# A change to a kernel

A Trainium2 kernel in raw Bass for eight cores. Each change is traced through the code before it is run; then its result is given, and at the end why.

## The inputs

From the reference program:

~~~python
kernel_name = 'mk_seq_preln_d1_jaxref_4096_3ba95e'
def setup_inputs(seed: int = 0):
    np.random.seed(seed)
    _w = jnp.asarray
    def _L0_attn_setup():
        import jax, jax.numpy as jnp
        import numpy as np
        B, S, H = (1, 2048, 4096)
        NH = 32
        Q_LORA, KV_LORA = (1536, 512)
        QK_NOPE, QK_ROPE = (128, 64)
        Q_HEAD = QK_NOPE + QK_ROPE
        V_HEAD = 128
        key = jax.random.key(seed)
        ks = jax.random.split(key, 12)
        def lin(k, out_d, in_d):
            s = 1.0 / np.sqrt(in_d)
            return jax.random.uniform(k, (out_d, in_d), jnp.float32, -s, s)
        return {'hidden_size': jax.random.normal(ks[0], (B, S, H), jnp.float32), 'Wq_c': lin(ks[1], Q_LORA, H), 'bq_c': jnp.zeros((Q_LORA,), jnp.float32), 'Wq_up': lin(ks[2], NH * Q_HEAD, Q_LORA), 'bq_up': jnp.zeros((NH * Q_HEAD,), jnp.float32), 'Wkv_c': lin(ks[3], KV_LORA + QK_ROPE, H), 'bkv_c': jnp.zeros((KV_LORA + QK_ROPE,), jnp.float32), 'Wkv_up': lin(ks[4], NH * (QK_NOPE + V_HEAD), KV_LORA), 'bkv_up': jnp.zeros((NH * (QK_NOPE + V_HEAD),), jnp.float32), 'Wo': lin(ks[5], H, V_HEAD), 'bo': jnp.zeros((H,), jnp.float32)}
    _L0_attn_in = _L0_attn_setup()
    def _L0_ffn_setup():
        import jax, jax.numpy as jnp
        import numpy as np
        B_, S, D_IN, D_OUT = (4, 2048, 4096, 4096)
        N, RANK, ALPHA = (8, 16, 32)
        SCALE = ALPHA / RANK
        key = jax.random.key(seed)
        kx, ka, kb, kw, kbias = jax.random.split(key, 5)
        x = jax.random.normal(kx, (B_, S, D_IN), dtype=jnp.float32)
        lora_A = jax.random.normal(ka, (N, RANK, D_IN), dtype=jnp.float32) * (1.0 / np.sqrt(D_IN))
        lora_B = jax.random.normal(kb, (N, D_OUT, RANK), dtype=jnp.float32) * (1.0 / np.sqrt(RANK))
        W = jax.random.normal(kw, (D_OUT, D_IN), dtype=jnp.float32) * (1.0 / np.sqrt(D_IN))
        bias = jax.random.normal(kbias, (D_OUT,), dtype=jnp.float32) * 0.01
        lora_weights = jnp.full((N,), 1.0 / N, dtype=jnp.float32)
        return {'x': x, 'lora_A': lora_A, 'lora_B': lora_B, 'W': W, 'bias': bias, 'lora_weights': lora_weights}
    _L0_ffn_in = _L0_ffn_setup()
    _d = {
        "L0_attn_hidden_size": _L0_attn_in["hidden_size"],
        "L0_attn_Wq_c": _L0_attn_in["Wq_c"],
        "L0_attn_bq_c": _L0_attn_in["bq_c"],
        "L0_attn_Wq_up": _L0_attn_in["Wq_up"],
        "L0_attn_bq_up": _L0_attn_in["bq_up"],
        "L0_attn_Wkv_c": _L0_attn_in["Wkv_c"],
        "L0_attn_bkv_c": _L0_attn_in["bkv_c"],
        "L0_attn_Wkv_up": _L0_attn_in["Wkv_up"],
        "L0_attn_bkv_up": _L0_attn_in["bkv_up"],
        "L0_attn_Wo": _L0_attn_in["Wo"],
        "L0_attn_bo": _L0_attn_in["bo"],
        "L0_ffn_lora_A": _L0_ffn_in["lora_A"],
        "L0_ffn_lora_B": _L0_ffn_in["lora_B"],
        "L0_ffn_W": _L0_ffn_in["W"],
        "L0_ffn_bias": _L0_ffn_in["bias"],
        "L0_ffn_lora_weights": _L0_ffn_in["lora_weights"],
    }
    _x0 = _d["L0_attn_hidden_size"]
    _d["L0_attn_hidden_size"] = jax.random.normal(jax.random.fold_in(jax.random.key(seed), 1), (1, 8192, 4096), dtype=_x0.dtype)
    del _x0
    return _d
~~~

## The kernel

This version passes the check below. Parts that the changes do not touch are left out, as marked.

~~~python
import math
import numpy as np
import concourse.bass as bass
import concourse.mybir as mybir
from concourse.bass_utils import run_bass_kernel_spmd
from contextlib import ExitStack
F32 = mybir.dt.float32
BF16 = mybir.dt.bfloat16
AF = mybir.ActivationFunctionType
ALU = mybir.AluOpType
AX = mybir.AxisListType
NCORE = 8
S = 8192
D = 4096
TOK = 1024
NPAIR = 16
NH = 32
NST = 32
QL = 1536
QH = 192
NOPE = 128
VH = 128
ISQ = 1.0 / math.sqrt(QH)
EPS = 1e-5
NTB = 16
FORDER = (4, 0, 1, 2, 3)
ST_SUM1 = 2
ST_SUM0 = 18
ST_NEGC = 24
ST_Q = (3, 5, 7, 11, 13, 15)
def build_nc():
    nc = bass.Bass("TRN2", target_bir_lowering=False)
    d_xT = nc.dram_tensor("xT_til", [NTB, 128, 32 * 512], F32, kind="ExternalInput")
    d_wqc = nc.dram_tensor("wqc_til", [4, 128, 32 * 384], F32, kind="ExternalInput")
    d_bqc = nc.dram_tensor("bqc_t", [128, 12], F32, kind="ExternalInput")
    d_wqup = nc.dram_tensor("wqup_til", [128, NPAIR, 12 * 384], F32, kind="ExternalInput")
    d_bqup = nc.dram_tensor("bqup_t", [128, 48], F32, kind="ExternalInput")
    d_wkvc = nc.dram_tensor("wkvc_til", [128, 32 * 576], F32, kind="ExternalInput")
    d_bkvc = nc.dram_tensor("bkvc_t", [128, 5], F32, kind="ExternalInput")
    d_wkK = nc.dram_tensor("wkK_til", [128, NH, 4 * 128], F32, kind="ExternalInput")
    d_bkK = nc.dram_tensor("bkupK_t", [128, 32], F32, kind="ExternalInput")
    d_wkV = nc.dram_tensor("wkV_til", [128, NH, 4 * 128], F32, kind="ExternalInput")
    d_bkV = nc.dram_tensor("bkvV_cols", [128, 32], F32, kind="ExternalInput")
    d_woT = nc.dram_tensor("woT", [VH, D], F32, kind="ExternalInput")
    d_bo = nc.dram_tensor("bo_t", [128, 32], F32, kind="ExternalInput")
    d_wfT = nc.dram_tensor("wffn_til", [32, 128, 32 * 128], F32, kind="ExternalInput")
    d_fb = nc.dram_tensor("ffnb_t", [128, 32], F32, kind="ExternalInput")
    d_laT = nc.dram_tensor("loraA_til", [128, 32 * 128], F32, kind="ExternalInput")
    d_lbT = nc.dram_tensor("loraBT", [128, D], F32, kind="ExternalInput")
    d_lw = nc.dram_tensor("lwrep", [128, 1], F32, kind="ExternalInput")
    d_ones = nc.dram_tensor("ones_row", [1, 128], F32, kind="ExternalInput")
    d_qcF = nc.dram_tensor("qcF_dram", [2, 128, 12 * 512], BF16)
    d_out = nc.dram_tensor("outT_c", [D, TOK], F32, kind="ExternalOutput")
    with ExitStack() as ctx:
        E = ctx.enter_context
        def sb(name, shape, dt=F32):
            return E(nc.sbuf_tensor(name, shape, dt))
        def sem(name):
            return E(nc.semaphore(name))
        sb_ones = sb("sb_ones", [1, 128])
        sb_bqc = sb("sb_bqc", [128, 12])
        sb_bqup = sb("sb_bqup", [128, 48])
        sb_bkvc = sb("sb_bkvc", [128, 5])
        sb_bkK = sb("sb_bkK", [128, 32])
        sb_bkV = sb("sb_bkV", [128, 32])
        sb_lw = sb("sb_lw", [128, 1])
        sb_coef = sb("sb_coef", [128, 1])
        sb_bvsum = sb("sb_bvsum", [128, 1])
        sb_invd = sb("sb_invd", [128, 128])
        sb_neg1 = sb("sb_neg1", [128, 1], BF16)
        sb_esq = sb("sb_esq", [128, 512])
        sb_nws = sb("sb_nws", [128, 5])
        sb_nwq = sb("sb_nwq", [128, 12])
        sb_invd_bf = sb("sb_invd_bf", [128, 128], BF16)
        sb_bo = sb("sb_bo", [128, 32])
# ... lines 76 to 87 left out
        AR_N = 51456
        OS_BASE = AR_N - 1536
        arena = sb("arena", [128, AR_N])
        class Carver:
            def __init__(self, base=0, limit=AR_N):
                self.off = base
                self.limit = limit
            def take(self, nfree, dtype):
                ef32 = nfree if dtype == F32 else (nfree + 1) // 2
                ef32 = (ef32 + 15) & ~15
                assert self.off + ef32 <= self.limit
                ap = arena[:, self.off:self.off + ef32]
                self.off += ef32
                if dtype == BF16:
                    ap = ap.bitcast(BF16)[:, 0:nfree]
                return ap
        ps = E(nc.psum_tensor("ps", [128, 4096], F32))
        def bank(b):
            return ps[:, b * 512:(b + 1) * 512]
        B = Carver()
        b_kvn = [B.take(S, BF16) for _ in range(4)]
        b_rope = B.take(S // 2, BF16)
        AB = B.off
        A = Carver(AB)
# ... lines 112 to 121 left out
        def a_wq(buf, dc):
            o = 2048 + 3072 * buf + (dc % 8) * 384
            return b_kvn[dc // 8][:, o:o + 384]
        B = Carver(a_x0, a_x0 + 4 * 2048)
        b_qch = B.take(12 * 512, BF16).rearrange("p (c f) -> p c f", c=12)
        b_wqup = B.take(12 * 384, BF16).rearrange("p (c f) -> p c f", c=12)
        b_Qn = [B.take(TOK, BF16) for _ in range(2)]
        b_Qr = [B.take(TOK, BF16) for _ in range(2)]
        b_wkK = [B.take(4 * 128, BF16).rearrange("p (c f) -> p c f", c=4)]
        b_wkV = [B.take(4 * 128, BF16).rearrange("p (c f) -> p c f", c=4)]
        B = Carver(AB, a_x0)
        b_K = [B.take(S, BF16) for _ in range(2)]
        b_Qn.append(B.take(TOK, BF16))
        b_Qr.append(B.take(TOK, BF16))
        B = Carver(a_x0 + 4 * 2048, OS_BASE)
        b_V = [B.take(S, BF16) for _ in range(2)]
# ... lines 138 to 145 left out
        C = Carver(0, 16384)
# ... lines 147 to 149 left out
        C = Carver(AB, AB + 4096)
        c_wf = [C.take(32 * 128, BF16).rearrange("p (c f) -> p c f", c=32) for _ in range(2)]
        C = Carver(a_x0, a_x0 + 3072 + 2304)
        c_xE = [C.take(TOK, F32) for _ in range(3)]
        c_woT = C.take(D, BF16)
        C = Carver(a_x0 + 8192, a_x0 + 8192 + 4096)
        c_xV = [C.take(TOK, F32) for _ in range(4)]
        C = Carver(a_x0 + 8192, a_x0 + 8192 + 4096)
        c_wf += [C.take(32 * 128, BF16).rearrange("p (c f) -> p c f", c=32) for _ in range(2)]
        C = Carver(16384, AB)
        c_lb = C.take(D, BF16)
        C = Carver(AB + 4096, a_x0)
        c_x2b = [C.take(TOK, BF16) for _ in range(8)]
        C = Carver(a_x0 + 3072 + 2304, a_x0 + 8192)
        c_m = C.take(TOK, F32)
        c_rs = C.take(TOK, F32)
        C = Carver(a_x0 + 8192 + 4096, OS_BASE)
# ... lines 167 to 174 left out
        def c_xT(i):
            return c_xV[i] if i < 4 else c_xE[i - 4] if i < 7 else c_ring[(i - 7) % 6]
        s_const = sem("s_const")
        s_xc = [sem(f"s_xc{i}") for i in range(8)]
# ... lines 179 to 182 left out
        s_qch = [sem("s_qch0"), sem("s_qch1")]
        s_qdup = sem("s_qdup")
        s_wkK = [sem("s_wkK0"), sem("s_wkK1")]
        s_wkV = [sem("s_wkV0"), sem("s_wkV1")]
# ... lines 187 to 216 left out
        nc_mm = sem("nc_mm")
        sc_mm = sem("sc_mm")
        pv_mm = sem("pv_mm")
        sum_mm = sem("sum_mm")
# ... lines 221 to 228 left out
        v_bvsum = sem("v_bvsum")
        q_ev = sem("q_ev")
        up_ev = sem("up_ev")
        os_zero = sem("os_zero")
        rope_mx = sem("rope_mx")
# ... lines 234 to 242 left out
        p_exp = sem("p_exp")
# ... lines 244 to 267 left out
        def kv_bank(tb, k):
            f = FORDER[k]
            return bank(f if f < 4 else 4 + 3 * (tb % 2))
        def ev_kv(tb, k):
            return (tb * 5 if tb < 2 else 24 + tb * 5) + k + 1
        def ev_q(j):
            return 10 + j + 1
        def xc(tb, c):
            n = tb * 4 + c
            return n % 8, 16 * (n // 8 + 1)
        def wait_phase_a(e):
            e.wait_ge(ev_fin, ev_kv(NTB - 1, 4))
            e.wait_ge(kv_mm, 5 * NTB)
            e.wait_ge(rope_lo, NTB)
            for i in range(2):
                e.wait_ge(s_rdup[i], 16 * NTB // 2)
            for i in range(2):
                e.wait_ge(s_qcst[i], 16 * 12)
        def wait_phase_b(e):
            e.wait_ge(os_bf, 1)
            e.wait_ge(pv_mm, NH * NST)
            e.wait_ge(p_exp, NH * NST * 2)
            e.wait_ge(up_ev, NH * 32)
        def wait_block_14(e):
            e.wait_ge(kv_mm, 5 * 15)
            e.wait_ge(sq_add, 16 * 15)
        def qev(p, g):
            return 8 * p + 4 * (g // 3) + (1, 2, 4)[g % 3]
        def up_bank(u):
            return bank(u % 4) if u < 32 else bank(6)
# ... lines 298 to 307 left out
        def wait_bank8(e, use):
            i = order8.index(use)
            if i == 0:
                return
            last = order8[i - 1]
            if last[0] == "q":
                e.wait_ge(q_ev, qev(last[1], last[2]))
            elif last[0] == "negc":
                e.wait_ge(negc, last[1] + 1)
            else:
                e.wait_ge(rcp, last[1] + 1)
        def sync_prog(y):
            for dst, src in [(sb_bo, d_bo), (sb_fb, d_fb), (sb_ones, d_ones), (sb_bqc, d_bqc),
# ... lines 321 to 323 left out
            def dup_rope(tb):
                y.wait_ge(ev_fin, ev_kv(tb, 0))
                y.dma_start(out=b_rope[64:128, tb * 256:tb * 256 + 256], in_=a_rst[tb % 2][0:64, :]).then_inc(s_rdup[tb % 2], 16)
            dup_rope(0)
            dup_rope(1)
# ... lines 329 to 333 left out
            for tb in range(2, NTB - 1):
                dup_rope(tb)
            def load_qch(p, half):
                y.dma_start(out=b_qch, in_=bass.AP(d_qcF, half * (128 * 12 * 512),
                                                   [[12 * 512, 128], [512, 12], [1, 512]])).then_inc(s_qch[half], 16)
            def dup_q_rope(p, half):
                y.wait_ge(q_ev, qev(p, 3 * half + 2))
                cols = slice(half * 512, half * 512 + 512)
                q0, q1 = b_Qr[2 * p % 3], b_Qr[(2 * p + 1) % 3]
                y.dma_start(out=q0[64:128, cols], in_=q0[0:64, cols]).then_inc(s_qdup, 16)
                y.dma_start(out=q1[0:64, cols], in_=q1[64:128, cols]).then_inc(s_qdup, 16)
            wait_block_14(y)
            for i in range(2):
# ... lines 347 to 357 left out
            def load_xT(i):
                slot = i if i < 7 else 7 + (i - 7) % 6
                y.dma_start(out=c_xT(i).rearrange("p (a b) -> p a b", a=2),
                            in_=bass.AP(d_xT, (i % 32) * 512, [[32 * 512, 128], [128 * 32 * 512, 2], [1, 512]])
                            ).then_inc(s_xT[slot], 16)
            y.wait_ge(pv_mm, NST * (NH - 1))
            y.wait_ge(q_mm, 6 * NPAIR)
            y.wait_ge(up_mm, 32 * NH)
            for i in range(13):
                load_xT(i)
            for i in range(13, 64):
                if i - 6 < 32:
                    y.wait_ge(x2_ev, i - 6 + 1)
                else:
                    y.wait_ge(fr_ev, 2 * (i - 6 - 32 + 1))
                load_xT(i)
            for i in range(4):
                y.wait_ge(s_out[i], 16 * 16)
        def gpsimd_prog(g):
            g.memset(a_w[:, :, 576:577], 1.0).then_inc(w1_set, 1)
            def load_x(n):
                g.dma_start(out=a_x[n % 8].rearrange("p c f -> p (c f)"),
                            in_=bass.AP(d_xT, (n // 4) * (128 * 32 * 512) + (n % 4) * 4096, [[32 * 512, 128], [1, 4096]])
                            ).then_inc(s_xc[n % 8], 16)
            def load_wq(pas):
                for l in range(4):
                    o = 2048 + 3072 * (pas % 2)
                    g.dma_start(out=b_kvn[l][:, o:o + 3072],
                                in_=bass.AP(d_wqc, pas * (128 * 32 * 384) + l * 3072, [[32 * 384, 128], [1, 3072]])
                                ).then_inc(s_wqc[pas % 2], 16)
# ... lines 388 to 398 left out
            for n in range(8, 4 * NTB):
# ... lines 400 to 402 left out
                elif m // 4 < 2:
                    g.wait_ge(qc_mm, 21 + 3 * (m // 4))
                else:
                    g.wait_ge(kv_mm, (m // 4 + 1) * 5)
                load_x(n)
            def load_wk(h):
                g.dma_start(out=b_wkK[h % 2], in_=bass.AP(d_wkK, h * 512, [[NH * 512, 128], [128, 4], [1, 128]])).then_inc(s_wkK[h % 2], 16)
                g.dma_start(out=b_wkV[h % 2], in_=bass.AP(d_wkV, h * 512, [[NH * 512, 128], [128, 4], [1, 128]])).then_inc(s_wkV[h % 2], 16)
            def load_wqup(p):
                g.dma_start(out=b_wqup, in_=bass.AP(d_wqup, p * (12 * 384), [[NPAIR * 12 * 384, 128], [384, 12], [1, 384]])).then_inc(s_wqup, 16)
# ... lines 413 to 416 left out
            for h in range(NH):
# ... lines 418 to 427 left out
                g.tensor_reduce(sb_km[:, :], sb_kmax[:, :], AX.C, ALU.max).then_inc(g_k, 1)
                if h % 2 == 0 and h // 2 + 1 < NPAIR:
                    g.wait_ge(q_mm, 6 * (h // 2 + 1))
                    load_wqup(h // 2 + 1)
            def load_wf(o):
                g.dma_start(out=c_wf[o % 4].rearrange("p c f -> p (c f)"),
                            in_=bass.AP(d_wfT, o * (128 * 32 * 128), [[32 * 128, 128], [1, 32 * 128]])).then_inc(s_wf[o % 4], 16)
            g.wait_ge(q_mm, 6 * NPAIR)
            g.wait_ge(up_mm, 32 * NH)
            g.wait_ge(sc_mm, 2 * NST * (NH - 1))
            g.dma_start(out=c_woT, in_=d_woT.ap()).then_inc(s_wo, 16)
            g.dma_start(out=c_la.rearrange("p c f -> p (c f)"), in_=d_laT.ap()).then_inc(s_la, 16)
            load_wf(0)
            load_wf(1)
            g.wait_ge(sc_mm, 2 * NST * NH)
            g.dma_start(out=c_lb, in_=d_lbT.ap()).then_inc(s_lb, 16)
            g.wait_ge(x2_ev, 4)
# ... lines 445 to 449 left out
        def scalar_prog(s):
            def squares(tb, i0, i1):
                for i in range(i0, i1):
                    slot, val = xc(tb, i // 4)
                    if i % 4 == 0:
                        s.wait_ge(s_xc[slot], val)
                    if i >= 2:
                        s.wait_ge(sq_add, tb * 16 + max(i - 2, 1))
                    elif tb > 0:
                        s.wait_ge(sq_add, (tb - 1) * 16 + 14 + i)
                    d = i % 4
                    s.activation(a_sq[i % 2], a_x[slot][:, 2 * d:2 * d + 2, :].rearrange("p c f -> p (c f)"),
                                 AF.Square).then_inc(sq_rdy, 1)
            def copy_row(tb):
                s.wait_ge(kv_mm, tb * 5 + 1)
                if tb >= 2:
                    s.wait_ge(ev1, ev_kv(tb - 2, 4) if tb >= 4 else ev_q(23))
                s.copy(a_m[tb % 2][64:65, :], kv_bank(tb, 0)[64:65, :]).then_inc(row_cp, 1)
            def copy_mean(tb):
                s.wait_ge(sb_mm, tb + 1)
                if tb >= 2:
                    s.wait_ge(ev2, ev_kv(tb - 2, 4) if tb >= 4 else ev_q(23))
                s.activation(a_rs[tb % 2], bank(5), AF.Square).then_inc(m2_cp1, 1)
                s.copy(a_m[tb % 2], bank(5)).then_inc(m_cp, 1)
            def root_rs(tb):
                s.wait_ge(var_r, tb + 1)
                s.activation(a_rs[tb % 2], a_rs[tb % 2], AF.Sqrt).then_inc(std_r, 1)
            def finish_kv(tb, k):
                f = FORDER[k]
                n = ev_kv(tb, k)
                s.wait_ge(ev2, n)
                cols = slice(tb * 512, tb * 512 + 512)
                if f == 4:
                    t = a_t[(n - 1) % 2][0:64, :].rearrange("p (j e k) -> p j e k", e=2, k=128)
                    s.activation(b_rope[0:64, tb * 256:tb * 256 + 256].rearrange("p (j k) -> p j k", k=128), t[:, :, 0, :],
                                 AF.Identity, bias=sb_bkvc[0:64, 4:5]).then_inc(rope_lo, 1)
                    if tb >= 2:
                        s.wait_ge(s_rdup[tb % 2], 16 * (tb // 2))
                    s.activation(a_rst[tb % 2][0:64, :].rearrange("p (j k) -> p j k", k=128), t[:, :, 1, :],
                                 AF.Identity, bias=sb_bkvc[0:64, 4:5]).then_inc(ev_fin, 1)
                else:
                    s.activation(b_kvn[f][:, cols], a_t[(n - 1) % 2], AF.Identity,
                                 bias=sb_bkvc[:, f:f + 1]).then_inc(ev_fin, 1)
            def finish_q(j):
                n = ev_q(j)
                fg = (j // 6) * 3 + j % 3
                s.wait_ge(ev2, n)
                if j >= 2:
                    s.wait_ge(s_qcst[j % 2], 16 * (j // 2))
                s.activation(a_qcst[j % 2], a_t[(n - 1) % 2], AF.Identity, bias=sb_bqc[:, fg:fg + 1]).then_inc(ev_fin, 1)
# ... lines 500 to 502 left out
            for tb in range(NTB):
                ahead = tb != 1 and tb < NTB - 1
                if ahead:
                    squares(tb + 1, 0, 4)
                copy_mean(tb)
                root_rs(tb)
                if ahead:
                    squares(tb + 1, 4, 6)
                finish_kv(tb, 0)
                finish_kv(tb, 1)
                if ahead:
                    squares(tb + 1, 6, 10)
                finish_kv(tb, 2)
                if ahead:
                    squares(tb + 1, 10, 14)
                finish_kv(tb, 3)
                if ahead:
                    squares(tb + 1, 14, 16)
                    copy_row(tb + 1)
                finish_kv(tb, 4)
                if tb == 1:
                    for j in range(24):
                        finish_q(j)
                    squares(2, 0, 16)
                    copy_row(2)
            wait_phase_a(s)
            def evict_up(u):
                h, i = u // 32, u % 32
                s.wait_ge(up_mm, u + 1)
                if i < 16:
                    if i == 0 and h >= 2:
                        s.wait_ge(sc_mm, 2 * NST * (h - 1))
                    s.activation(b_K[h % 2][:, i * 512:i * 512 + 512], up_bank(u), AF.Identity,
                                 bias=sb_bkK[:, h:h + 1]).then_inc(up_ev, 1)
                else:
                    if i == 16 and h >= 2:
                        s.wait_ge(pv_mm, NST * (h - 1))
                    s.copy(b_V[h % 2][:, (i - 16) * 512:(i - 16) * 512 + 512], up_bank(u)).then_inc(up_ev, 1)
            for u in range(32):
                evict_up(u)
            for h in range(NH):
                s.wait_ge(negc, h + 1)
                for st in range(NST):
                    n = h * NST + st
                    if n >= 3:
                        s.wait_ge(pv_mm, n - 2)
                        s.wait_ge(p_add, n - 2)
                    for half in range(2):
                        s.wait_ge(sc_mm, 2 * n + half + 1)
                        s.activation(b_P[n % 3][:, half * 1024:half * 1024 + 1024], ps[:, half * 1024:half * 1024 + 1024],
                                     AF.Exp, bias=sb_negc_col[:, h % 2:h % 2 + 1]).then_inc(p_exp, 1)
                    if h + 1 < NH:
                        evict_up((h + 1) * 32 + st)
            wait_phase_b(s)
            for dc in range(32):
                s.wait_ge(x2_ev, dc + 1)
                if dc >= 2:
                    s.wait_ge(sq2_add, max(dc - 2, 1))
                s.activation(c_sq[dc % 2], c_x2b[dc], AF.Square).then_inc(sq2_rdy, 1)
            s.wait_ge(mean_mm, 1)
            s.copy(c_m, ps[:, 0:1024]).then_inc(m2_cp, 1)
            s.wait_ge(var2, 1)
            s.activation(c_rs, c_rs, AF.Sqrt).then_inc(std2, 1)
            for i in range(64):
                s.wait_ge(fo, i + 1)
                s.dma_start(out=d_out[(i // 2) * 128:(i // 2) * 128 + 128, (i % 2) * 512:(i % 2) * 512 + 512],
                            in_=c_outs[i % 4]).then_inc(s_out[i % 4], 16)
        def vector_prog(v):
            v.wait_ge(s_const, 16 * 9)
            v.tensor_scalar(sb_coef[:, :], sb_lw[:, :], scalar1=2.0, scalar2=None, op0=ALU.mult).then_inc(v_coef, 1)
            v.reduce_sum(sb_bvsum[:, :], sb_bkV[:, :], AX.X).then_inc(v_bvsum, 1)
            v.memset(sb_invd[:, :], 1.0 / D).then_inc(a_set, 1)
            v.memset(sb_neg1[:, :], -1.0).then_inc(a_set, 1)
            v.memset(sb_onef[:, :], 1.0).then_inc(a_set, 1)
            v.memset(sb_invd_bf[:, :], 1.0 / D).then_inc(a_set, 1)
            v.tensor_tensor(sb_bres[:, :], sb_bo[:, :], sb_fb[:, :], ALU.add).then_inc(bres, 1)
            def add_squares(tb, i0, i1):
                for i in range(max(i0, 1), i1):
                    v.wait_ge(sq_rdy, tb * 16 + i + 1)
                    if i == 1:
                        if tb > 0:
                            v.wait_ge(sq_add, tb * 16)
                        v.tensor_tensor(a_acc, a_sq[0], a_sq[1], ALU.add).then_inc(sq_add, 1)
                    else:
                        v.wait_ge(sq_add, tb * 16 + i - 1)
                        v.tensor_tensor(a_acc, a_acc, a_sq[i % 2], ALU.add).then_inc(sq_add, 1)
                if i1 == 16:
                    v.wait_ge(sq_add, tb * 16 + 15)
                    if tb > 0:
                        v.wait_ge(eq_mm, tb)
                    v.tensor_tensor(sb_esq[:, :], a_acc[:, 0:512], a_acc[:, 512:1024], ALU.add).then_inc(sq_add, 1)
            def scales(tb):
                rs = a_rs[tb % 2]
                v.wait_ge(m2_cp1, tb + 1)
                v.wait_ge(eq_mm, tb + 1)
                v.scalar_tensor_tensor(rs, bank(6), EPS, rs, op0=ALU.add, op1=ALU.subtract).then_inc(var_r, 1)
                v.wait_ge(std_r, tb + 1)
                v.reciprocal(rs, rs).then_inc(rs_r, 1)
            def evict(n, rows, bk, nws, tb):
                t = a_t[(n - 1) % 2][0:rows, :]
                if n > 2:
                    v.wait_ge(ev_fin, n - 2)
                v.wait_ge(rs_r, tb + 1)
                v.wait_ge(m_cp, tb + 1)
                v.scalar_tensor_tensor(t, a_m[tb % 2][0:rows, :], nws, bk, op0=ALU.mult, op1=ALU.add).then_inc(ev1, 1)
                v.wait_ge(ev1, n)
                v.tensor_tensor(t, t, a_rs[tb % 2][0:rows, :], ALU.mult).then_inc(ev2, 1)
            def evict_kv(tb, k):
                f = FORDER[k]
                rows = 128 if f < 4 else 64
                v.wait_ge(kv_mm, tb * 5 + k + 1)
                v.wait_ge(nws_ev, 2)
                evict(ev_kv(tb, k), rows, kv_bank(tb, k)[0:rows, :], sb_nws[0:rows, f:f + 1], tb)
# ... lines 616 to 619 left out
            for tb in range(NTB):
                ahead = tb != 1 and tb < NTB - 1
                if ahead:
                    add_squares(tb + 1, 0, 4)
# ... lines 624 to 647 left out
            def evict_q(p, g):
                half, qch = g // 3, g % 3
                cols = slice(half * 512, half * 512 + 512)
                v.wait_ge(q_mm, 6 * p + g + 1)
                if p > 0:
                    v.wait_ge(q_max, p)
                if qch < 2:
                    h = 2 * p + qch
                    if h >= 3:
                        v.wait_ge(sc_mm, 2 * NST * (h - 2))
                    parts = [(b_Qn[h % 3], slice(0, 128))]
                else:
                    parts = [(b_Qr[2 * p % 3], slice(0, 64)), (b_Qr[(2 * p + 1) % 3], slice(64, 128))]
                    if p > 0:
                        v.wait_ge(sc_mm, 2 * NST * (2 * p - 1))
                n = qev(p, g) - len(parts)
                for i, (q, r) in enumerate(parts):
                    v.tensor_scalar(q[r, cols], bank(7)[r, :], scalar1=sb_bqup[r, 3 * p + qch:3 * p + qch + 1], scalar2=ISQ,
                                    op0=ALU.add, op1=ALU.mult).then_inc(q_ev, 1)
                for i, (q, r) in enumerate(parts):
                    v.wait_ge(q_ev, n + i + 1)
                    v.tensor_reduce(sb_qmx[r, g:g + 1], q[r, cols], AX.X, ALU.max, apply_absolute_value=True).then_inc(q_gmax, 1)
            def pair_max(p):
                v.wait_ge(q_gmax, 8 * p + 8)
                if p > 0:
                    v.wait_ge(g_q, p)
                v.tensor_reduce(sb_qmax[:, :], sb_qmx[:, :], AX.X, ALU.max).then_inc(q_max, 1)
            def k_tile_max(h, i):
                v.wait_ge(up_ev, 32 * h + i + 1)
                if h > 0:
                    v.wait_ge(k_max, h)
                v.tensor_reduce(sb_kmx[:, i:i + 1], b_K[h % 2][:, i * 512:i * 512 + 512], AX.X, ALU.max,
                                apply_absolute_value=True).then_inc(k_tmax, 1)
            def head_max(h):
                v.wait_ge(k_tmax, 16 * h + 16)
                v.wait_ge(rope_mx, 1)
                if h > 0:
                    v.wait_ge(g_k, h)
                v.tensor_reduce(sb_kmax[:, :], sb_kmx[:, :], AX.X, ALU.max).then_inc(k_max, 1)
            def bound(h):
                v.wait_ge(g_q, h // 2 + 1)
                v.wait_ge(g_k, h + 1)
                if h > 0:
                    v.wait_ge(nc_mm, h)
                v.tensor_tensor(sb_cqk[:, :], sb_qm[:, :], sb_km[:, :], ALU.mult).then_inc(cqk1, 1)
                v.wait_ge(cqk1, h + 1)
                v.tensor_scalar(sb_cqk[:, :], sb_cqk[:, :], scalar1=-float(QH), scalar2=-45.0,
                                op0=ALU.mult, op1=ALU.max).then_inc(cqk2, 1)
            def shift(h):
                v.wait_ge(nc_mm, h + 1)
                if h >= 2:
                    v.wait_ge(p_exp, 2 * NST * (h - 1))
                v.tensor_copy(sb_negc_col[:, h % 2:h % 2 + 1], bank(7)[:, 0:1]).then_inc(negc, 1)
            def epilogue(e):
                v.wait_ge(sum_mm, e + 1)
                v.reciprocal(b_fold, bank(7)).then_inc(rcp, 1)
                v.wait_ge(rcp, e + 1)
                v.wait_ge(pv_mm, 16 * (e + 1))
                v.tensor_tensor(b_fold, bank(4 + e % 2), b_fold, ALU.mult).then_inc(o_mul, 1)
                v.wait_ge(o_mul, e + 1)
                v.wait_ge(os_zero, 1)
                o = b_osum[:, (e % 2) * 512:(e % 2) * 512 + 512]
                if e > 1:
                    v.wait_ge(o_add, e - 1)
                v.tensor_tensor(o, o, b_fold, ALU.add).then_inc(o_add, 1)
            def row_sums(n):
                e, i = n // 16, n % 16
                pa, pb = b_P[n % 3][:, 0:1024], b_P[n % 3][:, 1024:2048]
                v.wait_ge(p_exp, 2 * n + 2)
                if i == 0:
                    if e > 0:
                        v.wait_ge(fold, e)
                    v.tensor_tensor(b_acc, pa, pb, ALU.add).then_inc(p_add, 1)
                else:
                    if i > 1:
                        v.wait_ge(acc_add, 15 * e + i - 1)
# ... lines 724 to 731 left out
            for g in range(3):
                evict_q(0, g)
            v.tensor_reduce(sb_kmx[:, 16:17], b_rope, AX.X, ALU.max, apply_absolute_value=True).then_inc(rope_mx, 1)
            for i in range(16):
                k_tile_max(0, i)
# ... lines 737 to 742 left out
            for h in range(NH):
                for st in range(NST):
                    row_sums(h * NST + st)
                    if h + 1 < NH and 1 <= st <= 16:
                        k_tile_max(h + 1, st - 1)
                    if st == ST_SUM1 and h > 0:
                        epilogue(2 * h - 1)
                    if st in ST_Q and h % 2 == 1 and h + 1 < NH:
                        evict_q((h + 1) // 2, ST_Q.index(st))
                    if st == ST_SUM0:
                        epilogue(2 * h)
                    if h + 1 < NH:
                        if st == 17:
                            head_max(h + 1)
                            if h % 2 == 1:
                                pair_max((h + 1) // 2)
                        if st == 20:
                            bound(h + 1)
                        if st == ST_NEGC:
                            shift(h + 1)
            epilogue(2 * NH - 1)
# ... lines 764 to 769 left out
            def add_squares2(dc):
                v.wait_ge(sq2_rdy, dc + 1)
                if dc == 1:
                    v.tensor_tensor(c_acc, c_sq[0], c_sq[1], ALU.add).then_inc(sq2_add, 1)
                else:
                    v.wait_ge(sq2_add, dc - 1)
                    v.tensor_tensor(c_acc, c_acc, c_sq[dc % 2], ALU.add).then_inc(sq2_add, 1)
            for dc in range(32):
                v.wait_ge(op_mm, dc + 1)
                v.wait_ge(s_xT[dc if dc < 7 else 7 + (dc - 7) % 6], 16 if dc < 7 else 16 * ((dc - 7) // 6 + 1))
                v.scalar_tensor_tensor(c_x2b[dc], ps[:, 3072:4096], sb_bo[:, dc:dc + 1], c_xT(dc),
                                       op0=ALU.add, op1=ALU.add).then_inc(x2_ev, 1)
# ... lines 782 to 789 left out
            def copy_sums(n):
                v.wait_ge(nw_mm, n + 1)
                v.tensor_copy(sb_nwf[:, n:n + 1], bank(7)[:, n:n + 1]).then_inc(nw_ev, 1)
# ... lines 793 to 801 left out
            for o in range(32):
                copy_sums(o + 1)
                for j in range(2):
                    n = 2 * o + j
                    half = slice(j * 512, j * 512 + 512)
                    if n >= 2:
                        v.wait_ge(fo, n - 1)
                    v.wait_ge(fr_mm, n + 1)
                    v.wait_ge(bres, 1)
                    v.wait_ge(s_xT[7 + (25 + o) % 6], 16 * ((25 + o) // 6 + 1))
                    v.scalar_tensor_tensor(c_t2[j], bank(6), sb_bres[:, o:o + 1], c_xT(32 + o)[:, half],
                                           op0=ALU.add, op1=ALU.add).then_inc(fr_ev, 1)
                    v.wait_ge(ff_mm, n + 1)
                    v.wait_ge(nw_ev, o + 2)
                    v.scalar_tensor_tensor(c_t1[j], c_m[:, half], sb_nwf[:, o + 1:o + 2], bank((2 * o + 4) % 6 + j),
                                           op0=ALU.mult, op1=ALU.add).then_inc(ff_a, 1)
                    v.wait_ge(ff_a, n + 1)
                    v.wait_ge(rs2, 1)
                    v.tensor_tensor(c_t1[j], c_t1[j], c_rs[:, half], ALU.mult).then_inc(ff_b, 1)
                    v.wait_ge(ff_b, n + 1)
                    v.wait_ge(fr_ev, n + 1)
# ... lines 823 to 825 left out
        def tensor_prog(t):
            def kv_chunk(tb, k, c):
                f = FORDER[k]
                rows = 128 if f < 4 else 65
                slot, val = xc(tb, c)
                if c == 0 and f == 4:
                    if tb == 1:
                        t.wait_ge(nws_ev, 2)
                    elif tb == 2:
                        t.wait_ge(nws_ev, 14)
                    elif tb > 2:
                        t.wait_ge(ev1, ev_kv(tb - 2, 0))
                elif c == 0 and tb > 0:
                    t.wait_ge(ev1, ev_q(20 + f) if tb == 2 else ev_kv(tb - 1, k))
                if k == 0:
                    t.wait_ge(s_xc[slot], val)
                    if tb == 0:
                        t.wait_ge(s_wkvc[c], 16)
                for d in range(8):
                    dc = c * 8 + d
                    mm = t.matmul(kv_bank(tb, k)[0:rows, :], a_w[:, dc, f * 128:f * 128 + rows], a_x[slot][:, d, :],
                                  start=(dc == 0), stop=(dc == 31))
                if c == 3:
                    mm.then_inc(kv_mm, 1)
                elif k == 4 and tb >= 2:
                    mm.then_inc(x_rd, 1)
            def kv_block(tb, k):
                for c in range(4):
                    kv_chunk(tb, k, c)
            def statistics(tb):
                t.wait_ge(row_cp, tb + 1)
                if tb > 0:
                    t.wait_ge(m_cp, tb)
                    t.wait_ge(m2_cp1, tb)
                t.matmul(bank(5), sb_invd[64:65, :], a_m[tb % 2][64:65, :], start=True, stop=True).then_inc(sb_mm, 1)
                t.wait_ge(sq_add, (tb + 1) * 16)
                if tb > 0:
                    t.wait_ge(var_r, tb)
                t.matmul(bank(6), sb_invd[:, :], sb_esq[:, :], start=True, stop=True).then_inc(eq_mm, 1)
            def weight_sums(bk, col, rows, chunks):
                for dc in range(32):
                    mm = t.matmul(bk[0:rows, col:col + 1], chunks(dc), sb_neg1[:, :], start=(dc == 0), stop=(dc == 31))
                return mm
            t.wait_ge(s_const, 16 * 9)
            t.wait_ge(a_set, 4)
# ... lines 871 to 874 left out
            for f in range(5):
                rows = 128 if f < 4 else 64
                mm = weight_sums(bank(7), f, rows, lambda dc: a_w[:, dc, f * 128:f * 128 + rows])
            mm.then_inc(nws_mm, 1)
            statistics(0)
            for tb in range(1, NTB):
# ... lines 881 to 885 left out
                if tb == 1:
                    for j in range(24):
# ... lines 888 to 891 left out
                        if qtb == 0:
                            t.wait_ge(nws_ev, 2 + fg)
                            weight_sums(bank(4), 8 + fg, 128, lambda dc: a_wq(pas % 2, dc)[:, fi * 128:fi * 128 + 128]).then_inc(nws_mm, 1)
                        t.wait_ge(ev1, ev_kv(1, j + 1) if j < 4 else ev_q(j - 4))
                        for dc in range(32):
                            mm = t.matmul(bank(j % 4), a_wq(pas % 2, dc)[:, fi * 128:fi * 128 + 128],
                                          a_x[qtb * 4 + dc // 8][:, dc % 8, :], start=(dc == 0), stop=(dc == 31))
                            if pas == 3 and fi == 2 and dc in (7, 15, 23):
                                mm.then_inc(x_rd, 1)
                        mm.then_inc(qc_mm, 1)
            def q_group(p, g):
                half, qch = g // 3, g % 3
                if qch == 0:
                    t.wait_ge(s_qch[half], 16 * (p + 1))
                t.wait_ge(s_wqup, 16 * (p + 1))
                wait_bank8(t, ("q", p, g))
                for ql in range(12):
                    mm = t.matmul(bank(7), b_wqup[:, ql, qch * 128:qch * 128 + 128], b_qch[:, ql, :],
                                  start=(ql == 0), stop=(ql == 11))
                mm.then_inc(q_mm, 1)
            def up_tile(u):
                h, i = u // 32, u % 32
                if i == 0:
                    t.wait_ge(s_wkK[h % 2], 16 * (h // 2 + 1))
                if i == 16:
                    t.wait_ge(s_wkV[h % 2], 16 * (h // 2 + 1))
                if u >= 32:
                    t.wait_ge(up_ev, u)
                elif u >= 4:
                    t.wait_ge(up_ev, u - 3)
                bk = up_bank(u)
                if i < 16:
                    for lat in range(4):
                        mm = t.matmul(bk, b_wkK[h % 2][:, lat, :], b_kvn[lat][:, i * 512:i * 512 + 512],
                                      start=(lat == 0), stop=(lat == 3))
                else:
                    for c in range(4):
                        k = (i - 16) * 512 + c * 128
                        for lat in range(4):
                            mm = t.matmul(bk[:, c * 128:c * 128 + 128], b_kvn[lat][:, k:k + 128], b_wkV[h % 2][:, lat, :],
                                          start=(lat == 0), stop=(lat == 3))
                mm.then_inc(up_mm, 1)
            def shift_mm(h):
                t.wait_ge(cqk2, h + 1)
                wait_bank8(t, ("negc", h))
                t.matmul(bank(7)[:, 0:1], sb_ones[:, :], sb_cqk[:, :], start=True, stop=True).then_inc(nc_mm, 1)
            def sums_mm(e):
                t.wait_ge(fold, e + 1)
                wait_bank8(t, ("sum", e))
                t.matmul(bank(7), sb_onef[:, :], b_fold, start=True, stop=True).then_inc(sum_mm, 1)
            def scores(n):
                h, st = n // NST, n % NST
                qb, i = st // 16, st % 16
                if st == 0:
                    t.wait_ge(up_ev, 32 * (h + 1))
                    t.wait_ge(q_ev, 8 * (h // 2 + 1))
                    t.wait_ge(s_qdup, 64 * (h // 2 + 1))
                q = slice(qb * 512, qb * 512 + 512)
                qn, qr, kk = b_Qn[h % 3][:, q], b_Qr[h % 3], b_K[h % 2]
                for j in range(4):
                    if n > 0 and j % 2 == 0:
                        t.wait_ge(p_exp, 2 * n - 1 + j // 2)
                    t.matmul(bank(j), kk[:, (4 * i + j) * 128:(4 * i + j) * 128 + 128], qn, start=True, stop=False)
                for j in range(2):
                    kp = slice((2 * i + j) * 128, (2 * i + j) * 128 + 128)
                    t.matmul(bank(2 * j), b_rope[0:64, kp], qr[0:64, q], start=False, stop=True, tile_position=(0, 0))
                    t.matmul(bank(2 * j + 1), b_rope[64:128, kp], qr[64:128, q], start=False, stop=True,
                             tile_position=(64, 0)).then_inc(sc_mm, 1)
            def values(n):
                h, st = n // NST, n % NST
                e, i = n // 16, st % 16
                if i == 0 and e >= 2:
                    t.wait_ge(o_mul, e - 1)
                t.wait_ge(p_exp, 2 * n + 2)
                for j in range(4):
                    mm = t.matmul(bank(4 + e % 2), b_V[h % 2][:, (4 * i + j) * 128:(4 * i + j) * 128 + 128],
                                  b_P[n % 3][:, j * 512:j * 512 + 512], start=(i == 0 and j == 0), stop=(i == 15 and j == 3))
                mm.then_inc(pv_mm, 1)
            t.wait_ge(ev1, ev_kv(NTB - 1, 0))
            for g in range(3):
                q_group(0, g)
            wait_phase_a(t)
            for u in range(16):
                up_tile(u)
            for g in range(3, 6):
                q_group(0, g)
            for u in range(16, 32):
                up_tile(u)
            shift_mm(0)
            for h in range(NH):
                for st in range(NST):
                    n = h * NST + st
                    scores(n)
                    if n > 0:
                        values(n - 1)
                    if h + 1 < NH:
                        up_tile((h + 1) * 32 + st)
                    if st == ST_SUM1 and h > 0:
                        sums_mm(2 * h - 1)
                    if st in ST_Q and h % 2 == 1 and h + 1 < NH:
                        q_group((h + 1) // 2, ST_Q.index(st))
                    if st == ST_SUM0:
                        sums_mm(2 * h)
                    if st == ST_NEGC and h + 1 < NH:
                        shift_mm(h + 1)
            values(NH * NST - 1)
            sums_mm(2 * NH - 1)
            wait_phase_b(t)
            def attention_out(dc):
                if dc > 0:
                    t.wait_ge(x2_ev, dc)
                for j in range(2):
                    mm = t.matmul(bank(6 + j), c_woT[:, dc * 128:dc * 128 + 128], b_osbf[:, j * 512:j * 512 + 512],
                                  start=True, stop=True)
                mm.then_inc(op_mm, 1)
            def use_x2(dc):
                t.wait_ge(x2_ev, dc + 1)
                for b, w, done in ((0, sb_invd_bf[:, :], mean_mm), (2, c_la[:, dc, :], la_mm), (4, c_wf[0][:, dc, :], None)):
                    for j in range(2):
                        mm = t.matmul(bank(b + j), w, c_x2b[dc][:, j * 512:j * 512 + 512], start=(dc == 0),
                                      stop=(dc == 31 and b < 4))
                    if dc == 31 and b < 4:
                        mm.then_inc(done, 1)
            t.wait_ge(s_wo, 16)
            attention_out(0)
            t.wait_ge(s_la, 16)
            t.wait_ge(s_wf[0], 16)
            for dc in range(1, 32):
                attention_out(dc)
                use_x2(dc - 1)
            use_x2(31)
            t.wait_ge(sq2_add, 31)
            for j in range(2):
                mm = t.matmul(bank(6 + j), sb_invd[:, :], c_acc[:, j * 512:j * 512 + 512], start=True, stop=True)
            mm.then_inc(eq2_mm, 1)
            def row_sums(n):
                if n == 0:
                    t.wait_ge(var2, 1)
                else:
                    t.wait_ge(nw_ev, n)
                for dc in range(32):
                    w = c_la[:, dc, :] if n == 0 else c_wf[(n - 1) % 4][:, dc, :]
                    mm = t.matmul(bank(7)[:, n:n + 1], w, sb_neg1[:, :], start=(dc == 0), stop=(dc == 31))
                mm.then_inc(nw_mm, 1)
            def residual(o, j):
                n = 2 * o + j
                if n > 0:
                    t.wait_ge(fr_ev, n)
                else:
                    t.wait_ge(var2, 1)
                t.matmul(bank(6), c_woT[:, o * 128:o * 128 + 128], b_osbf[:, j * 512:j * 512 + 512],
                         start=True, stop=True).then_inc(fr_mm, 1)
            def ffn(o):
                b = (2 * o + 4) % 6
# ... lines 1046 to 1050 left out
                for j in range(2):
                    if o >= 3:
                        t.wait_ge(ff_a, 2 * (o - 3) + j + 1)
                    for dc in range(32):
                        mm = t.matmul(bank(b + j), c_wf[o % 4][:, dc, :], c_x2b[dc][:, j * 512:j * 512 + 512],
                                      start=(dc == 0), stop=False)
                    if j == 0 and o > 1:
                        residual(o - 2, 1)
                    if j == 0 and o == 1:
                        row_sums(1)
                row_sums(o + 1)
            def lora(o):
                b = (2 * o + 4) % 6
                for j in range(2):
                    t.matmul(bank(b + j), c_lb[:, o * 128:o * 128 + 128], c_hT[:, j * 512:j * 512 + 512],
                             start=False, stop=True).then_inc(ff_mm, 1)
            row_sums(0)
            ffn(1)
# ... lines 1069 to 1072 left out
            for o in range(32):
                residual(o, 0)
                if o + 2 < 32:
                    ffn(o + 2)
                    lora(o + 2)
                else:
                    residual(o, 1)
        with nc.Block() as block:
# ... lines 1081 to 1086 left out
def _stage(inputs):
    g = lambda k: np.asarray(inputs[k], np.float32)
    X = g("L0_attn_hidden_size").reshape(S, D)
# ... lines 1090 to 1104 left out
    C = np.ascontiguousarray
    PERM, KPERM, VPERM = [], [], []
# ... lines 1107 to 1143 left out
    XT = X.reshape(NTB, 512, 32, 128).transpose(0, 3, 2, 1).reshape(NTB, 128, 32 * 512)
# ... lines 1145 to 1150 left out
def kernel(**inputs):
    in_maps = _stage(inputs)
    nc = build_nc()
    res = run_bass_kernel_spmd(nc, in_maps, core_ids=list(range(NCORE)))
    out = np.concatenate([np.asarray(res.results[c]["outT_c"]).T for c in range(NCORE)], axis=0)
    return out.reshape(1, S, D).astype(np.float32)
~~~

## The check

Each version is built for the chip and then run in the instruction-level simulator with its race detector on. The run must end, and the outputs must be finite and agree with the reference within bounds. A version can fail by a data race, a semaphore race, a deadlock, NaN or inf, wrong values, a read of memory that it has not written, or a refusal by the build. The simulator fills memory that was never written with NaN and refuses most reads of bytes that still belong to an earlier tile.

## Change 1, to the kernel above

~~~diff
--- before.py
+++ after.py
@@ -27,7 +27,7 @@
 ST_SUM1 = 2
 ST_SUM0 = 18
 ST_NEGC = 24
-ST_Q = (3, 5, 7, 11, 13, 15)
+ST_Q = (5, 7, 9, 11, 13, 15)
 def build_nc():
     nc = bass.Bass("TRN2", target_bir_lowering=False)
     d_xT = nc.dram_tensor("xT_til", [NTB, 128, 32 * 512], F32, kind="ExternalInput")
@@ -551,8 +551,8 @@
                         s.wait_ge(sc_mm, 2 * n + half + 1)
                         s.activation(b_P[n % 3][:, half * 1024:half * 1024 + 1024], ps[:, half * 1024:half * 1024 + 1024],
                                      AF.Exp, bias=sb_negc_col[:, h % 2:h % 2 + 1]).then_inc(p_exp, 1)
-                    if h + 1 < NH:
-                        evict_up((h + 1) * 32 + st)
+                        if half == 0 and 0 < n <= 32 * (NH - 1):
+                            evict_up(31 + n)
             wait_phase_b(s)
             for dc in range(32):
                 s.wait_ge(x2_ev, dc + 1)
@@ -939,27 +939,40 @@
                 t.wait_ge(fold, e + 1)
                 wait_bank8(t, ("sum", e))
                 t.matmul(bank(7), sb_onef[:, :], b_fold, start=True, stop=True).then_inc(sum_mm, 1)
-            def scores(n):
+            def rope_half(n, half):
                 h, st = n // NST, n % NST
                 qb, i = st // 16, st % 16
-                if st == 0:
-                    t.wait_ge(up_ev, 32 * (h + 1))
-                    t.wait_ge(q_ev, 8 * (h // 2 + 1))
-                    t.wait_ge(s_qdup, 64 * (h // 2 + 1))
-                q = slice(qb * 512, qb * 512 + 512)
-                qn, qr, kk = b_Qn[h % 3][:, q], b_Qr[h % 3], b_K[h % 2]
-                for j in range(4):
-                    if n > 0 and j % 2 == 0:
-                        t.wait_ge(p_exp, 2 * n - 1 + j // 2)
-                    t.matmul(bank(j), kk[:, (4 * i + j) * 128:(4 * i + j) * 128 + 128], qn, start=True, stop=False)
-                for j in range(2):
-                    kp = slice((2 * i + j) * 128, (2 * i + j) * 128 + 128)
-                    t.matmul(bank(2 * j), b_rope[0:64, kp], qr[0:64, q], start=False, stop=True, tile_position=(0, 0))
-                    t.matmul(bank(2 * j + 1), b_rope[64:128, kp], qr[64:128, q], start=False, stop=True,
-                             tile_position=(64, 0)).then_inc(sc_mm, 1)
+                if half == 0:
+                    if st == 0:
+                        t.wait_ge(up_ev, 32 * h + 16 if h > 0 else 32)
+                        t.wait_ge(q_ev, 8 * (h // 2 + 1))
+                        t.wait_ge(s_qdup, 64 * (h // 2 + 1))
+                    if n > 0:
+                        t.wait_ge(p_exp, 2 * n - 1)
+                qr, q = b_Qr[h % 3], slice(qb * 512, qb * 512 + 512)
+                kp = slice((2 * i + half) * 128, (2 * i + half) * 128 + 128)
+                t.matmul(bank(2 * half), b_rope[0:64, kp], qr[0:64, q], start=(half == 0), stop=(half == 1),
+                         tile_position=(0, 0))
+                mm = t.matmul(bank(2 * half + 1), b_rope[64:128, kp], qr[64:128, q], start=(half == 0), stop=(half == 1),
+                              tile_position=(64, 0))
+                if half == 1:
+                    mm.then_inc(sc_mm, 1)
+            def nope_half(n, half):
+                h, st = n // NST, n % NST
+                qb, i = st // 16, st % 16
+                if half == 1 and n > 0:
+                    t.wait_ge(p_exp, 2 * n)
+                qn, kk = b_Qn[h % 3][:, qb * 512:qb * 512 + 512], b_K[h % 2]
+                for j in (2 * half, 2 * half + 1):
+                    mm = t.matmul(bank(j), kk[:, (4 * i + j) * 128:(4 * i + j) * 128 + 128], qn,
+                                  start=(half == 1), stop=(half == 0))
+                if half == 0:
+                    mm.then_inc(sc_mm, 1)
             def values(n):
                 h, st = n // NST, n % NST
                 e, i = n // 16, st % 16
+                if st == 0:
+                    t.wait_ge(up_ev, 32 * (h + 1))
                 if i == 0 and e >= 2:
                     t.wait_ge(o_mul, e - 1)
                 t.wait_ge(p_exp, 2 * n + 2)
@@ -978,14 +991,20 @@
             for u in range(16, 32):
                 up_tile(u)
             shift_mm(0)
+            last = NH * NST - 1
+            rope_half(0, 0)
+            nope_half(0, 0)
+            nope_half(0, 1)
             for h in range(NH):
                 for st in range(NST):
                     n = h * NST + st
-                    scores(n)
-                    if n > 0:
-                        values(n - 1)
+                    rope_half(n, 1)
+                    if n < last:
+                        rope_half(n + 1, 0)
+                        nope_half(n + 1, 0)
                     if h + 1 < NH:
                         up_tile((h + 1) * 32 + st)
+                    values(n)
                     if st == ST_SUM1 and h > 0:
                         sums_mm(2 * h - 1)
                     if st in ST_Q and h % 2 == 1 and h + 1 < NH:
@@ -994,7 +1013,8 @@
                         sums_mm(2 * h)
                     if st == ST_NEGC and h + 1 < NH:
                         shift_mm(h + 1)
-            values(NH * NST - 1)
+                    if n < last:
+                        nope_half(n + 1, 1)
             sums_mm(2 * NH - 1)
             wait_phase_b(t)
             def attention_out(dc):
~~~

### Trace

1. Hunks, in order.
- `ST_Q` becomes (5, 7, 9, 11, 13, 15): this moves where `q_group` and `evict_q` run in odd heads (bank 7, `q_mm`, `q_ev`).
- `scalar_prog`: `evict_up` moves between the two exps of step n, as `evict_up(31 + n)` for 0 < n <= 992 (bank 6, `b_K`, `b_V`, `up_mm`, `up_ev`).
- `scores` is split into `rope_half` and `nope_half`: banks 0 to 3, `sc_mm`, `p_exp`; the start wait on `up_ev` falls to `32 * h + 16` for h > 0 and stays 32 at h = 0.
- `values` gains a wait `up_ev, 32 * (h + 1)` at st 0.
- The tensor main loop is reordered: half 0 of step n+1 is issued before `values(n)`, and its half 1 nope at the end of step n. The trailing `values` call goes.

2. `ST_Q` and bank 7. In one head the tensor order was sum at 2, q at 3 to 15, sum at 18, negc at 24. It is now 2, then 5 to 15, then 18, 24. Is `order8` upset? Its definition is left out; the relative order of uses is the same in both tuples. Vector runs `epilogue(2h-1)` at 2 and `evict_q` at the same st values, so q group 0 at st 5 waits on the rcp from st 2, and group 1 at st 7 on the eviction at st 5. Six entries still serve six groups, and `ST_Q.index(st)` gives 0 to 5.

3. Accumulation flags. Half 0: `rope_half(n, 0)` has `start=(half == 0)` true on banks 0 and 1, then `nope_half(n, 0)` has start False, stop True. Half 1: nope starts on banks 2 and 3, and `rope_half(n, 1)` closes them. Each bank gets one starter covering all 128 output partitions and 512 columns, so every bit of the bank is cleared and then set, and the second matmul adds. Between the starter and closer of half 1 no other matmul hits banks 2 and 3; between those of half 0 nothing intervenes. The sums are the same two products as before.

4. Row tiles. The rope pair uses tiles (0, 0) and (64, 0) in separate banks: 0 and 1, or 2 and 3. A K=128 nope matmul occupies both row groups, so it is not a second independent row tile beside a rope one. The Trainium skill states that matmuls start and complete in program order, so the increment on the last matmul of each half covers its predecessors.

5. `sc_mm` numbering. The preamble issues rope(0,0), nope(0,0) giving 1, and nope(0,1). Iteration 0: rope(0,1) gives 2, then nope(1,0) gives 3. Iteration n: rope(n,1) gives 2n+2, nope(n+1,0) gives 2n+3. Iteration 1023: rope(1023,1) gives 2048, with no prefetch since n is `last`. Scalar waits `2 * n + half + 1`, which is 2n+1 for banks 0, 1 and 2n+2 for banks 2, 3: the matching halves.

6. Bank reuse against the exps. `rope_half(n+1, 0)` waits `p_exp` >= 2(n+1)-1 = 2n+1, which is exp half 0 of n, the reader of banks 0 and 1. `nope_half(n+1, 1)` waits 2n+2, the reader of banks 2 and 3. `rope_half(n+1, 1)` follows that on the same queue. For n = 0 there is no exp; banks 0 to 3 last held `up_tile` 0 to 31, and `up_ev` >= 32 in `rope_half(0, 0)` shows all evicted. No PSUM collision remains among these.

7. Up tiles. Does the moved eviction pair with the right tile? Scalar n=1 evicts 32, n=500 evicts 531, n=992 evicts 1023. With 32 from the first loop, `up_ev` ends at 1024 = NH*32, as `wait_phase_b` wants. Tensor issues `up_tile(32 + n)` in iteration n, so tile 31+n comes from iteration n-1, after nope(n,0). `up_tile(32 + n)` waits `up_ev` >= 32+n, supplied by scalar n between its exps. Bank 6 has one writer and one reader strictly alternating.

8. Is there a cycle? Iteration n on tensor: rope(n,1) waits nothing; rope(n+1,0) waits exp (n,0), whose score was made in iteration n-1. `up_tile(32+n)` waits the eviction of tile 31+n, made in iteration n-1. `values(n)` waits exp (n,1), whose score came from rope(n,1) at the head of this iteration. Scalar n additionally needs `pv_mm` and `p_add` >= n-2, that is `values(n-3)` and row sums of n-3, all earlier. The chain advances.

9. Head boundary. For h = 1, `rope_half(32, 0)` in iteration 31 needs `up_ev` >= 48: tile 47 is evicted at scalar n=16. It is a K tile (i=15), so all of `b_K[1]` is present. `values(32)` needs 64: tile 63 is issued in iteration 31 and evicted at scalar n=32 after exp (32,0), whose scores come from iteration 31. `negc` >= 2 comes from vector st 24 of head 0. `q_ev` and `s_qdup` for head 2 are produced in head 1 up to st 15, before iteration 63 needs them. No stall forever here.

10. Overwriting `b_K` and `b_V`. Head h's first eviction runs at n = 32(h-1)+1, with the wait `sc_mm` >= 64(h-1), meaning head h-2 is fully scored; for h=2 that is 64 at n=33. V starts at i=16, with `pv_mm` >= 32(h-1): the last `values` of head h-2. Each new count still means what it did.

11. Q slots. `evict_q` waits `sc_mm` 64(h-2) for `b_Qn[h % 3]`, or 64(2p-1) for `b_Qr`. Could the early rope of a next head read a slot being rewritten? At head 2p-1 the slots written belong to heads 2p and 2p+1, last used by 2p-3 and 2p-2; head 2p-1's slot is the third. Its prefetch touches only that one, and head 2p's prefetch waits for the fresh values.

12. Vector's side. `k_tile_max(h+1, st-1)` needs `up_ev` 32(h+1)+st, reached by scalar n = 32h+st before its half 1 exp, while `row_sums(n)` just before already needs that exp. The last, st 16, precedes `head_max` at 17. So the later eviction costs no deadlock.

13. Values and epilogues. `values(n)` raises `pv_mm` to n+1 in iteration n. For e = 2h+1 at n = 32h+16, `o_mul` >= 2h comes from `epilogue(2h-1)` at st 2. `sums_mm(2h)` at st 18 uses the fold made after row sums of st 15; the fold lines are partly left out, and vector's program order there is untouched. `b_P[n % 3]` is rewritten only after `pv_mm` and `p_add` >= n-2.

14. Phase C loads. `pv_mm` >= 992, `up_mm` >= 1024 and `sc_mm` >= 1984 or 2048 still mean head 30 finished or head 31 scored. `c_wf` 0 and 1 land on `b_K[0]`, head 30's; `c_xV` on `b_V[0]`, head 30's; `c_lb` on `b_rope` after 2048, whose last increment is the last rope matmul. Ring, `c_la` and `load_wk` lines are left out, and their counters keep their meaning.

15. Weighing: no fault was found. The riskiest access is the prefetch of head h+1's K inside head h, closed by `t.wait_ge(up_ev, 32 * h + 16 if h > 0 else 32)`, with V closed by the new wait in `values`. The residual risk is in left-out lines such as `order8` and the gpsimd loop. The forecast is a pass.

Verdict before the run: it passes the check (chance of passing: 88 in 100).

### Result

The version passed the check. It also gave the right result on a Trainium2 chip.

## Why change 1 passed

A near version failed with a data race:

~~~text
PsumBankConflict: PSUM bank conflict (core 0): PE WRITE(ps) and the earlier Activation READ(ps) both use PSUM bank 0, partitions 0-31, and nothing orders them: the earlier instruction is Activation instruction #469 and engine PE is only synchronized with Activation instructions through #468.
Prior Instruction I-48765 : ACT TensorCopy out=[dt.bfloat16@arena_set+77888:[[102912, 128], [1, 512]]] in=[dt.float32@ps_set:[[4096, 128], [1, 512]]]  update:S[up_ev]++1
[cut]
~~~

From that version to this one:

~~~diff
--- before.py
+++ after.py
@@ -945,5 +945,5 @@
                 if half == 0:
                     if st == 0:
-                        t.wait_ge(up_ev, 32 * h + 16)
+                        t.wait_ge(up_ev, 32 * h + 16 if h > 0 else 32)
                         t.wait_ge(q_ev, 8 * (h // 2 + 1))
                         t.wait_ge(s_qdup, 64 * (h // 2 + 1))
~~~

The place most easily broken is the first write into banks 0 to 3. `up_bank(u)` gives `bank(u % 4)` for u < 32, so tiles 28 to 31 are the last to use those banks before scoring. `up_tile(31)` itself waits only for `up_ev` 28, so at `rope_half(0, 0)` the tensor queue has seen tiles 0 to 27 evicted. Tile 28, in bank 0, may still be under copy on the scalar engine.

The line that closes it is `t.wait_ge(up_ev, 32 * h + 16 if h > 0 else 32)`. The near version asked for 16 at h = 0, which adds nothing to the 28 already held. Its message fits: a PE write to bank 0, an earlier ACT TensorCopy that updates `up_ev`, ordered only "through #468". Of the copies that read bank 0 and raise `up_ev` (tiles 16, 20, 24 and 28), only tile 28's is not covered by a count of 28, so instruction #469 is tile 28's copy into `b_V[0]`.

For h > 0 the lower count is enough, because `up_bank` is then `bank(6)`; 32h + 16 covers `b_K`, and banks 0 and 1 are guarded by `p_exp`. V is covered by the new wait in `values`.

The rule comes from the Trainium skill's PSUM page and the message: two engines on one bank and quadrant need an order. The old `scores` waited for 32 at h = 0.

The trace in hindsight. Step 6 decided it: "`up_ev` >= 32 in `rope_half(0, 0)` shows all evicted", the count whose absence broke the near version. 

Recounted: `sc_mm` ends at 2048, `up_ev` at 32 + 992 = 1024, and tile 47 (`up_ev` 48) is evicted at scalar n = 16.

Step 2 on `order8`, step 13 on the fold, and step 14 on the ring, `c_la` and the calls of `load_wk` rested on left-out lines. Step 4's remark that a K=128 matmul is no second row tile is an inference. The result settles these doubts for the simulator, and the chip run gave the right values.

To carry over. When a prefetch lowers a start wait, check everything the old count protected: here `up_ev` guarded the K data, the V data and, for the first head only, the PSUM banks that the setup tiles shared with the scores.
